# A change to a kernel

A Trainium2 kernel in raw Bass. Each change is traced through the code before it is run; then its result is given, and at the end why.

## The inputs

From the reference program:

~~~python
kernel_name = 'mk_xattn_ffn_d2_seqx_r4_8c0225'
~~~

The reference program's inputs, by name, type and shape:

~~~text
x: float32 [8, 256, 512]
ctx_512: float32 [8, 256, 128]
L0_xattn_Wq: float32 [512, 512]
L0_xattn_Wkv_expand: float32 [1024, 128]
L0_xattn_Wout: float32 [512, 512]
L0_ffn_W1: float32 [2048, 512]
L0_ffn_W2: float32 [512, 2048]
L1_xattn_Wq: float32 [2048, 512]
L1_xattn_w_kc_q: float32 [16, 128, 384]
L1_xattn_w_kc_kv: float32 [16, 128, 128]
L1_xattn_W_qr: float32 [16, 384, 64]
L1_xattn_W_kr: float32 [16, 128, 64]
L1_xattn_Wo: float32 [512, 2048]
L1_ffn_router_w: float32 [8, 512]
L1_ffn_down_w: float32 [8, 16, 512]
L1_ffn_up_w: float32 [8, 512, 16]
~~~

## The kernel

This version passes the check below. Parts that the changes do not touch are left out, as marked.

~~~python
from contextlib import ExitStack
import concourse.bass as bass
from concourse import mybir
F32 = mybir.dt.float32
F32R = mybir.dt.float32r
BF16 = mybir.dt.bfloat16
U32 = mybir.dt.uint32
ALU = mybir.AluOpType
ACT = mybir.ActivationFunctionType
AX = mybir.AxisListType
P = 128
B, S, D = 8, 256, 512
TPB = S // P
TILES = B * TPB
DC = D // P
CTX = 128
DMA = 16
EPS = 1e-5
H0, HD0 = 16, 32
GROUPS = H0 // 4
F = 2048
# ... lines 22 to 25 left out
E, EI = 8, 16
G = E * EI
def products(pe, out, pairs, start=True, stop=True):
    last = None
    for n, (lh, ll, rh, rl) in enumerate(pairs):
        pe.matmul(out, ll, rh, start=start and n == 0, stop=False)
        pe.matmul(out, lh, rl, start=False, stop=False)
        last = pe.matmul(out, lh, rh, start=False, stop=stop and n == len(pairs) - 1)
    return last
def f32(ap):
    return ap.bitcast(F32)
# ... lines 37 to 44 left out
    def sb(self, name, shape, dt=F32):
        return self.stack.enter_context(self.nc.sbuf_tensor(f"{self.phase}_{name}", shape, dt))
    def ps(self, name, shape, dt=F32):
        return self.stack.enter_context(self.nc.psum_tensor(f"{self.phase}_{name}", shape, dt))
    def sem(self, name):
        return self.stack.enter_context(self.nc.semaphore(f"{self.phase}_{name}"))
# ... lines 51 to 57 left out
    def place(self, name, start, shape, dt=F32):
        return self.nc.alloc_sbuf_tensor_at(name, shape, dt, offset=self.offset + start * self.UNIT)[:]
# ... lines 60 to 63 left out
def inverse_deviations(nc, phase, mv, rstd, loads=()):
    with Memory(nc, phase) as m:
        var = m.sb("var", [P, TILES])
        dev = m.sb("dev", [P, TILES])
        sq = m.sb("sq", [P, TILES])
        var_ready, dev_ready = m.sem("var_ready"), m.sem("dev_ready")
        with m.block() as block:
            @block.sync
            def _(sp):
                for dst, src, arrived in loads:
                    sp.dma_start(dst, src).then_inc(arrived, DMA)
# ... lines 75 to 88 left out
            def _(act):
                act.wait_ge(var_ready, 1)
                act.activation(dev[:, :], var[:, :], ACT.Sqrt).then_inc(dev_ready, 1)
# ... lines 92 to 114 left out
        n, hi = self.at0 - skipped, self.hi0 - skipped_hi
# ... lines 116 to 125 left out
def layer0_attention(nc, io, X, mv, rstd, ident, identb, store, w1_raw, w1_in):
    with Memory(nc, "a") as m:
# ... lines 128 to 132 left out
            raw = w.sb("raw", [P, 5 * 1024])
# ... lines 134 to 142 left out
                def _(sp):
                    sp.dma_start(raws[0], io["wq0"].rearrange("(c p) n -> p c n", p=P)).then_inc(w_in[0], DMA)
                    sp.dma_start(raws[1], io["wkv0"]).then_inc(w_in[1], DMA)
                    sp.dma_start(raws[2], io["wo0"].rearrange("(c p) n -> p c n", p=P)).then_inc(w_in[2], DMA)
                    sp.dma_start(identf[:, :], io["ident"]).then_inc(c_in, DMA)
                    sp.dma_start(maskf[:, :], io["mask"]).then_inc(c_in, DMA)
                @block.gpsimd
                def _(pool):
                    pool.wait_ge(c_in, 2 * DMA)
                    pool.tensor_copy(identb[:, :], identf[:, :])
                    pool.tensor_copy(maskb[:, :], maskf[:, :])
                @block.scalar
                def _(act):
                    for g in range(TILES // XG):
                        act.dma_start(X[:, XG * g:XG * g + XG, :],
                                      io["x"].rearrange("(t p) d -> p t d", p=P)[:, XG * g:XG * g + XG, :]
                                      ).then_inc(x_in[g], DMA)
                    for i, hi in enumerate((wq_h, wkv_h, wo_h)):
                        act.wait_ge(w_in[i], DMA)
                        act.activation(hi[:], raws[i], ACT.Copy).then_inc(split_hi, 1)
# ... lines 163 to 178 left out
        yT_h, yT_l = m.sb("yT_h", [P, DC, S], F32R), m.sb("yT_l", [P, DC, S], F32R)
# ... lines 180 to 185 left out
        neg_max = m.sb("neg_max", [P, 8])
        sums, inv0, inv1 = m.sb("sums", [P, 8]), m.sb("inv0", [P, 4]), m.sb("inv1", [P, 4])
# ... lines 188 to 195 left out
        y_ready, v_ready, v_moved = m.sem("y_ready"), m.sem("v_ready"), m.sem("v_moved")
        worked, work_hi, work_free = m.sem("worked"), m.sem("work_hi"), m.sem("work_free")
        stacked = [m.sem(f"stacked{j}") for j in range(4)]
        scored, maxed, exped, normed = m.sem("scored"), m.sem("maxed"), m.sem("exped"), m.sem("normed")
        inverted, normed_pool = m.sem("inverted"), m.sem("normed_pool")
        turned, evac_act, evac_dve = m.sem("turned"), m.sem("evac_act"), m.sem("evac_dve")
        SCALE = float(HD0) ** -0.5
# ... lines 203 to 221 left out
        with m.block() as block:
# ... lines 223 to 249 left out
            def _(pe):
# ... lines 251 to 280 left out
                def piece(step, n, bank, slot, nb, ready):
# ... lines 282 to 315 left out
                    elif kind == "out":
                        if i == 0:
                            pe.wait_ge(work_free, ready)
                        tok = slice(i * P, (i + 1) * P)
# ... lines 320 to 350 left out
            def _(act):
# ... lines 352 to 357 left out
                def exponentials(slot, i, part):
# ... lines 359 to 362 left out
                    for h in range(4):
                        at = part * 4 * P + h * width
                        m_at = part * 4 + h
                        last = act.activation(probs[i % 2][:, at:at + width], src[:, h, :], ACT.Exp,
                                              bias=neg_max[:, m_at:m_at + 1], scale=SCALE,
                                              accum_out=sums[:, m_at:m_at + 1])
# ... lines 369 to 372 left out
                def split(step, n, bank, nb):
                    kind, i, out = kind_of(step), int(step.strip("'")[-1]), work[bank]
                    act.wait_ge(worked, n + 1)
                    if kind == "lnt":
                        hi = act.activation(yT_h[:, :, i * P:(i + 1) * P], out[:, :].rearrange("p (c t) -> p c t", c=DC),
                                            ACT.Copy)
                    elif kind == "proj":
# ... lines 380 to 382 left out
                        hi = act.activation(qk_h[:, :, i, :], out[:, :].rearrange("p (a t) -> p a t", a=2), ACT.Copy)
                    else:
                        hi = act.activation(c_h[:, i, :], out[:, 0:S], ACT.Copy)
# ... lines 386 to 396 left out
                def slots(b, steps, at):
                    for i, slot_steps in enumerate(steps):
                        slot = b * 4 + i
                        todo = [x for x in slot_steps if kind_of(x) in SPLIT0]
                        turned = any(x[0] == "T" for x in slot_steps)
# ... lines 402 to 419 left out
            def _(pool):
                def normalise(slot, i):
                    pool.wait_ge(inverted, slot + 1)
                    p0 = probs[i % 2][:, 0:4 * P].rearrange("p (h k) -> p h k", h=4)
                    pool.tensor_tensor(p0, p0, inv0[:, :].unsqueeze(2).broadcast_to([P, 4, P]), ALU.mult
                                       ).then_inc(normed_pool, 1)
                with pool.Fori(0, B) as b:
                    for i in range(4):
                        normalise(b * 4 + i, i)
            @block.vector
            def _(dve):
                def normalise_y(nb):
                    for t in range(TPB):
                        tile = nb * TPB + t
                        dve.tensor_scalar(y[:, t, :], X[:, bass.ds(tile, 1), :].rearrange("p a d -> p (a d)"),
                                          mv[:, bass.ds(tile, 1), 0:1].rearrange("p a d -> p (a d)"),
                                          rstd[:, bass.ds(tile, 1)], ALU.subtract, ALU.mult).then_inc(y_ready, 1)
# ... lines 437 to 451 left out
                def normalise(slot, i):
                    dve.wait_ge(exped, 2 * slot + 2)
                    dve.reciprocal(inv1[:, :], sums[:, 4:8])
                    dve.drain()
                    p1 = probs[i % 2][:, 4 * P:12 * P].rearrange("p (h k) -> p h k", h=4)
                    for h in range(4):
                        last = dve.tensor_scalar(p1[:, h, :], p1[:, h, :], inv1[:, h:h + 1], None, ALU.mult)
                    last.then_inc(normed, 1)
# ... lines 460 to 462 left out
                def piece(step, n, n_hi, bank, nb):
                    kind, i, out = kind_of(step), int(step.strip("'")[-1]), work[bank]
                    if kind in SPLIT0:
                        dve.wait_ge(work_hi, n_hi + 1)
                        if kind == "lnt":
                            hi = yT_h[:, :, i * P:(i + 1) * P]
                            lo, src = yT_l[:, :, i * P:(i + 1) * P], out[:, :].rearrange("p (c t) -> p c t", c=DC)
                        elif kind == "proj":
                            hi, lo = qk_h[:, :, i, :], qk_l[:, :, i, :]
                            src = out[:, :].rearrange("p (a t) -> p a t", a=2)
                        else:
                            hi, lo, src = c_h[:, i, :], c_l[:, i, :], out[:, 0:S]
# ... lines 475 to 482 left out
                    else:
                        tile = nb * TPB + i
                        xt = X[:, bass.ds(tile, 1), :].rearrange("p a d -> p (a d)")
                        dve.tensor_tensor(xt, xt, out[:, :], ALU.add).then_inc(work_free, 1)
                def new_stats(nb):
                    for i in range(TPB):
                        xt = X[:, bass.ds(nb * TPB + i, 1), :].rearrange("p a d -> p (a d)")
# ... lines 490 to 531 left out
CH = 4
def quantise_weights(nc, w1_raw, w2_raw, w1, w2, mean, w1_in, w2_in):
    with Memory(nc, "bw") as w:
        raw, dst = ([a.rearrange("p c n -> p (c n)").rearrange("p (c n) -> p c n", c=CH) for a in pair]
                    for pair in ((w1_raw, w2_raw), (w1, w2)))
        part, total = w.sb("part", [P, 2, CH]), w.sb("total", [P, 2])
# ... lines 538 to 541 left out
        with w.block() as block:
            @block.gpsimd
            def _(pool):
                pool.memset(ones[:, :], 1.0).then_inc(ones_ready, 1)
# ... lines 546 to 551 left out
            def _(pe):
                pe.wait_ge(ones_ready, 1)
                for i in range(2):
                    pe.wait_ge(summed, i + 1)
                    pe.matmul(all_sums[:, i:i + 1], ones[:, :], total[:, i:i + 1], start=True, stop=True).then_inc(crossed, 1)
            @block.vector
            def _(dve):
                def sums(i):
# ... lines 560 to 586 left out
def layer0_feed_forward(nc, io, X, mv, rstd, identb, store, w1_raw, w1_in, ahead, ahead_in):
    with Memory(nc, "b") as m:
# ... lines 589 to 605 left out
        up = m.ps("up", [P, F])
# ... lines 607 to 610 left out
        upped, silued = m.sem("upped"), m.sem("silued")
        h_scaled, h_rounded, h_quant = m.sem("h_scaled"), m.sem("h_rounded"), m.sem("h_quant")
        h_turned, h_copied, downed, added = m.sem("h_turned"), m.sem("h_copied"), m.sem("downed"), m.sem("added")
        HALF = FC // 2
        def all_steps(eng, step):
            for t in range(-3, 1):
                step(t, t % 2, t)
            with eng.Fori(0, (TILES - 4) // 2) as r:
                step(2 * r + 1, 1, None)
                step(2 * r + 2, 0, None)
            for t in range(TILES - 3, TILES):
                step(t, t % 2, t)
        def has(t, ahead):
            return t is None or 0 <= t + ahead < TILES
        def after(eng, sem, n):
            if not isinstance(n, int) or n > 0:
                eng.wait_ge(sem, n)
        with m.block() as block:
            @block.sync
            def _(sp):
                wq, kcq, wqr, kckv = ahead
                sp.dma_start(kcq, io["kcq"].rearrange("h (c p) k -> p h c k", p=P)).then_inc(ahead_in, DMA)
                sp.dma_start(wqr, io["wqr"].rearrange("h (c p) r -> p h c r", p=P)).then_inc(ahead_in, DMA)
                sp.dma_start(wq, io["wq1"].rearrange("(h k) d -> k h d", k=P)).then_inc(ahead_in, DMA)
                sp.dma_start(kckv, io["kckv"].rearrange("h k d -> k h d")).then_inc(ahead_in, DMA)
            @block.tensor
            def _(pe):
                def step(t, par, at):
# ... lines 639 to 671 left out
            def _(act):
                def step(t, par, at):
# ... lines 674 to 694 left out
            def _(dve):
# ... lines 696 to 700 left out
                def add_output(t, par):
                    dve.wait_ge(downed, t + 1)
                    xt = X[:, bass.ds(t, 1), :].rearrange("p a d -> p (a d)")
# ... lines 704 to 727 left out
                def new_stats(t):
                    xt = X[:, bass.ds(t, 1), :].rearrange("p a d -> p (a d)")
# ... lines 730 to 732 left out
                def step(t, par, at):
# ... lines 734 to 749 left out
def score_weights(nc, A_h, A_l, ahead, ahead_in, ident, loads):
    with Memory(nc, "cw") as w:
        wq, kcq, wqr, _ = ahead
# ... lines 753 to 756 left out
        turned = [w.ps(f"turned{i}", [P, D]) for i in range(4)]
# ... lines 758 to 761 left out
        with w.block() as block:
            @block.sync
            def _(sp):
                for dst, src, arrived in loads[0]:
                    sp.dma_start(dst, src).then_inc(arrived, DMA)
                sp.wait_ge(midT_made, 2)
                for dst, src, arrived in loads[1]:
                    sp.dma_start(dst, src).then_inc(arrived, DMA)
# ... lines 770 to 803 left out
            def _(act):
# ... lines 805 to 808 left out
                for g in range(2):
                    act.wait_ge(mid_made, g + 1)
                    act.activation(mid[:, 2 * g * PB:2 * (g + 1) * PB, :], turned[g][:, :].rearrange("p (h r) -> p h r", r=R1),
                                   ACT.Copy).then_inc(mid_moved, 1)
                for p in range(PAIRS):
                    act.wait_ge(AT_made, p + 1)
                    act.activation(AT[:, p, :], banks[2 + p % 2][:, :], ACT.Copy).then_inc(AT_moved, 1)
# ... lines 816 to 820 left out
            def _(dve):
                for n in range(2 * DC):
                    cols = slice(n // DC * D, (n // DC + 1) * D)
                    dve.wait_ge(A_hi, n + 1)
                    dve.tensor_tensor(A_l[:, n % DC, cols], turned[2 + n % 2][:, :], f32(A_h[:, n % DC, cols]),
                                      ALU.subtract).then_inc(A_lo, 1)
def value_weights(nc, io, kr_h, kr_l, VO_h, VO_l, kckv, wo, wo_in, rope_first):
    with Memory(nc, "cv") as w:
        kr = w.sb("kr", [P, H1 * R1])
        banks = [w.ps(f"bank{i}", [P, D]) for i in range(4)]
        kr_in, made, split_hi, split_lo, kr_hi = (
            w.sem("kr_in"), w.sem("made"), w.sem("split_hi"), w.sem("split_lo"), w.sem("kr_hi"))
        with w.block() as block:
            @block.sync
            def _(sp):
                sp.dma_start(kr[:], io["kr"]).then_inc(kr_in, DMA)
            @block.gpsimd
            def _(pool):
                rope_first(pool)
            @block.tensor
            def _(pe):
                pe.wait_ge(wo_in, DMA)
                for h in range(H1):
                    if h >= 4:
                        pe.wait_ge(split_lo, h - 3)
                    pe.matmul(banks[h % 4][:, :], kckv[:, h, :], wo[:, h, :], start=True, stop=True).then_inc(made, 1)
            @block.scalar
            def _(act):
                act.wait_ge(kr_in, DMA)
                act.activation(kr_h[:, :], kr[:, :], ACT.Copy).then_inc(kr_hi, 1)
                for h in range(H1):
                    act.wait_ge(made, h + 1)
                    act.activation(VO_h[:, h, :], banks[h % 4][:, :], ACT.Copy).then_inc(split_hi, 1)
            @block.vector
            def _(dve):
                dve.wait_ge(kr_hi, 1)
                dve.tensor_tensor(kr_l[:, :], kr[:, :], f32(kr_h[:, :]), ALU.subtract)
                for h in range(H1):
                    dve.wait_ge(split_hi, h + 1)
                    dve.tensor_tensor(VO_l[:, h, :], banks[h % 4][:, :], f32(VO_h[:, h, :]), ALU.subtract
                                      ).then_inc(split_lo, 1)
def layer1_attention(nc, io, X, mv, rstd, ident, store, ahead, ahead_in, expert_raw, expert_in):
    with Memory(nc, "c") as m:
        A_h, A_l = (store.place(name, at, [P, DC, H1 * R1], F32R) for name, at in (("A_h", 18), ("A_l", 22)))
        VO_h, VO_l = (store.place(name, at, [P, H1, D], F32R) for name, at in (("VO_h", 0), ("VO_l", 8)))
        wo, wo_in = store.place("wo1", 8, [P, H1, D]), m.sem("wo_in")
# ... lines 867 to 872 left out
        table_in, ctx_in, kv_ready = m.sem("table_in"), m.sem("ctx_in"), m.sem("kv_ready")
        def make_rope(pool, b, par):
            pool.wait_ge(ctx_in, (b + 1) * DMA)
            pool.tensor_tensor(ctx_raw[:], ctx_raw[:], table[:], ALU.mult)
            pool.drain()
            pool.tensor_tensor(ctx_sum[:], ctx_raw[:, 0:2, :], ctx_raw[:, 2:4, :], ALU.add)
            pool.drain()
            pool.tensor_copy(kv_h[par][:], ctx_sum[:])
            pool.drain()
            pool.tensor_tensor(kv_l[par][:], ctx_sum[:], f32(kv_h[par][:]), ALU.subtract).then_inc(kv_ready, 1)
        def rope_first(pool):
            pool.wait_ge(table_in, DMA)
# ... lines 885 to 892 left out
        yT_h, yT_l = m.sb("yT_h", [P, DC, S], F32R), m.sb("yT_l", [P, DC, S], F32R)
        qk_h, qk_l = m.sb("qk_h", [P, 2 * S], F32R), m.sb("qk_l", [P, 2 * S], F32R)
        own = (slice(0, R1), slice(R1, P))
        neg_max, sums, inv = m.sb("neg_max", [P, 4]), m.sb("sums", [P, 4]), m.sb("inv", [P, 4])
# ... lines 897 to 901 left out
        turn = [m.ps(f"turn{i}", [P, 2 * S]) for i in range(2)]
        bank_a, bank_b = m.ps("bank_a", [P, D]), m.ps("bank_b", [P, D])
        acc = [m.ps(f"acc{i}", [P, D]) for i in range(TPB)]
        y_ready = m.sem("y_ready")
        a_made, a_hi, a_free = m.sem("a_made"), m.sem("a_hi"), m.sem("a_free")
        b_made, b_hi, b_free = m.sem("b_made"), m.sem("b_hi"), m.sem("b_free")
        scored, maxed, exped, normed = m.sem("scored"), m.sem("maxed"), m.sem("exped"), m.sem("normed")
        turned, turn_hi, turn_lo = m.sem("turned"), m.sem("turn_hi"), m.sem("turn_lo")
        outed, added = m.sem("outed"), m.sem("added")
# ... lines 911 to 915 left out
        def b_no(b, slot, what, last=False):
# ... lines 917 to 929 left out
        with m.block() as block:
            @block.sync
            def _(sp):
                for dst, name in zip(expert_raw, ("wd", "wu", "iota")):
                    src = io[name].rearrange("(c p) n -> p c n", p=P) if name == "wd" else io[name]
                    sp.dma_start(dst[:], src).then_inc(expert_in, DMA)
                with sp.Fori(1, B) as b:
                    sp.wait_ge(kv_ready, b)
                    sp.dma_start(ctx_raw[:], io["ctx1"][bass.ds(b, 1), :, :, :].rearrange("b p a s -> p (b a) s")
                                 ).then_inc(ctx_in, DMA)
# ... lines 940 to 950 left out
            def _(pe):
                def transpose_y(b, t):
                    bank, made = ((bank_a, a_made), (bank_b, b_made))[t]
                    pe.wait_ge(y_ready, b * TPB + t + 1)
# ... lines 955 to 964 left out
                def scores(b, p, n_proj):
                    pe.wait_ge(a_free, n_proj + 1)
                    if not first(b * PAIRS + p):
                        pe.wait_ge(exped, b * PAIRS + p)
# ... lines 969 to 976 left out
                def transpose_probs(s, p):
                    pe.wait_ge(normed, s + 1)
                    for k in range(2):
# ... lines 980 to 983 left out
                        last.then_inc(turned, 1)
# ... lines 985 to 993 left out
                def project_out(b, p, n_pv, tiles=range(TPB)):
                    pe.wait_ge(b_free, n_pv + 1)
                    if p == 0 and not first(b):
                        pe.wait_ge(added, b * TPB)
# ... lines 998 to 1041 left out
            def _(act):
                def split_y(t, n):
                    bank, made, hi = ((bank_a, a_made, a_hi), (bank_b, b_made, b_hi))[t]
                    act.wait_ge(made, n + 1)
                    act.activation(yT_h[:, :, t * P:(t + 1) * P], bank[:, :].rearrange("p (c t) -> p c t", c=DC), ACT.Copy
                                   ).then_inc(hi, 1)
                def split_proj(n):
                    act.wait_ge(a_made, n + 1)
                    act.activation(qk_h[:, :], bank_a[:, :], ACT.Copy).then_inc(a_hi, 1)
                def split_context(n):
                    act.wait_ge(b_made, n + 1)
                    act.activation(c_h[:, :], bank_b[:, :], ACT.Copy).then_inc(b_hi, 1)
                def split_probs(s):
                    for k in range(2):
                        act.wait_ge(turned, 2 * s + k + 1)
                        act.activation(pT_h[:, k, :], turn[k][:, :], ACT.Copy).then_inc(turn_hi, 1)
                def exponentials(s, p, h):
                    if h == 0 and (not isinstance(s, int) or s >= 2):
                        act.wait_ge(turned, 2 * s - 2)
                    act.wait_ge(maxed, 2 * s + h + 1)
                    for t in range(TPB):
                        i = 2 * h + t
                        last = act.activation(probs[p % 2][:, i, :], score[h][:, t, :], ACT.Exp, bias=neg_max[:, i:i + 1],
                                              accum_out=sums[:, i:i + 1])
                    if h == 1:
                        last.then_inc(exped, 1)
                def slots(b, par, is_first, is_last):
                    for p in range(PAIRS):
                        s = b * PAIRS + p
                        if p == LASTP and not is_last:
                            split_y(0, a_no(b, p, "lnt"))
                            split_y(1, b_no(b, p, "lnt"))
# ... lines 1074 to 1083 left out
                split_y(0, 0)
                split_y(1, 0)
                split_proj(1)
                all_slots(slots)(act)
                split_probs(B * PAIRS - 1)
                split_context(b_no(B - 1, LASTP, "pv", True) + 1)
            @block.vector
            def _(dve):
                def normalise_y(b):
                    for t in range(TPB):
                        tile = b * TPB + t
                        dve.tensor_scalar(y[:, t, :], X[:, bass.ds(tile, 1), :].rearrange("p a d -> p (a d)"),
                                          mv[:, bass.ds(tile, 1), 0:1].rearrange("p a d -> p (a d)"),
                                          rstd[:, bass.ds(tile, 1)], ALU.subtract, ALU.mult).then_inc(y_ready, 1)
                def split_y(t, n):
                    bank, hi, free = ((bank_a, a_hi, a_free), (bank_b, b_hi, b_free))[t]
                    dve.wait_ge(hi, n + 1)
                    cols = slice(t * P, (t + 1) * P)
                    dve.tensor_tensor(yT_l[:, :, cols], bank[:, :].rearrange("p (c t) -> p c t", c=DC), f32(yT_h[:, :, cols]),
                                      ALU.subtract).then_inc(free, 1)
                def split_proj(n):
                    dve.wait_ge(a_hi, n + 1)
                    dve.tensor_tensor(qk_l[:, :], bank_a[:, :], f32(qk_h[:, :]), ALU.subtract).then_inc(a_free, 1)
                def split_context(n):
                    dve.wait_ge(b_hi, n + 1)
                    dve.tensor_tensor(c_l[:, :], bank_b[:, :], f32(c_h[:, :]), ALU.subtract).then_inc(b_free, 1)
                def split_probs(s):
                    for k in range(2):
                        dve.wait_ge(turn_hi, 2 * s + k + 1)
                        dve.tensor_tensor(pT_l[:, k, :], turn[k][:, :], f32(pT_h[:, k, :]), ALU.subtract).then_inc(turn_lo, 1)
                def maxima(s):
                    for h in range(2):
                        dve.wait_ge(scored, 2 * s + h + 1)
                        dve.tensor_reduce(neg_max[:, 2 * h:2 * h + 2], score[h][:, :, :], AX.X, ALU.max, negate=True
                                          ).then_inc(maxed, 1)
                def normalise(s, p):
                    dve.wait_ge(exped, s + 1)
                    dve.reciprocal(inv[:, :], sums[:, :])
                    dve.drain()
                    for i in range(4):
                        last = dve.tensor_scalar(probs[p % 2][:, i, :], probs[p % 2][:, i, :], inv[:, i:i + 1], None, ALU.mult)
                    last.then_inc(normed, 1)
                def add_output(b):
                    for t in range(TPB):
                        xt = X[:, bass.ds(b * TPB + t, 1), :].rearrange("p a d -> p (a d)")
                        dve.wait_ge(outed, b * TPB + t + 1)
                        dve.tensor_tensor(xt, xt, acc[t][:, :], ALU.add).then_inc(added, 1)
                def new_stats(b, t):
                    xt = X[:, bass.ds(b * TPB + t, 1), :].rearrange("p a d -> p (a d)")
                    tile_stats(dve, xt, stats[:, t, :], new_mv[:, t, :])
                    dve.drain()
                    dve.tensor_copy(mv[:, bass.ds(b * TPB + t, 1), :].rearrange("p a d -> p (a d)"), new_mv[:, t, :])
                def slots(b, par, is_first, is_last):
                    for p in range(PAIRS):
                        s = b * PAIRS + p
                        maxima(s)
                        if p == LASTP and not is_last:
                            split_y(0, a_no(b, p, "lnt"))
                            split_y(1, b_no(b, p, "lnt"))
                        if p > 0 or not is_first:
                            split_probs(s - 1)
                        if p < LASTP:
                            split_proj(a_no(b, p, "proj"))
                        normalise(s, p)
                        if p == LASTP and not is_last:
                            split_proj(a_no(b, p, "proj"))
                        if p == LASTP - 1 and not is_last:
                            normalise_y(b + 1)
                        if p > 0 or not is_first:
                            split_context(b_no(b, p, "pv", is_last))
                        if p == 1 and not is_first:
                            add_output(b - 1)
                        if p in (3, 4) and not is_first:
                            new_stats(b - 1, p - 3)
                normalise_y(0)
                split_y(0, 0)
                split_y(1, 0)
                split_proj(1)
                all_slots(slots)(dve)
                split_probs(B * PAIRS - 1)
                split_context(b_no(B - 1, LASTP, "pv", True) + 1)
                add_output(B - 1)
                dve.drain()
                for t in range(TPB):
# ... lines 1168 to 1334 stand in the diff
        mv = g.sb("mean_var", [P, TILES, 2])
        rstd = g.sb("rstd", [P, TILES])
        ident = g.sb("ident", [P, P])
        identb = g.sb("identb", [P, P], BF16)
        store = Store(nc, g, 28)
        w1_raw = store.place("w1_raw", 0, [P, DC, F])
        ahead = (store.place("wq1", 0, [P, H1, D]), store.place("kcq", 8, [P, H1, 3, P]),
                 store.place("wqr", 14, [P, H1, 3, R1]), store.place("kckv", 26, [P, H1, CTX]))
        w1_in, ahead_in = g.sem("w1_in"), g.sem("ahead_in")
        expert_raw = (g.sb("wd", [P, DC, G + E]), g.sb("wu", [P, D]), g.sb("iota", [P, E]))
        expert_in = g.sem("expert_in")
        layer0_attention(nc, io, X, mv, rstd, ident, identb, store, w1_raw, w1_in)
        layer0_feed_forward(nc, io, X, mv, rstd, identb, store, w1_raw, w1_in, ahead, ahead_in)
        layer1_attention(nc, io, X, mv, rstd, ident, store, ahead, ahead_in, expert_raw, expert_in)
        layer1_experts(nc, out, X, mv, rstd, ident, expert_raw, expert_in)
def arrays(x, ctx_512, L0_xattn_Wq, L0_xattn_Wkv_expand, L0_xattn_Wout, L0_ffn_W1, L0_ffn_W2, L1_xattn_Wq, L1_xattn_w_kc_q,
           L1_xattn_w_kc_kv, L1_xattn_W_qr, L1_xattn_W_kr, L1_xattn_Wo, L1_ffn_router_w, L1_ffn_down_w, L1_ffn_up_w):
    import numpy as np
    c = np.ascontiguousarray
    x, ctx = np.asarray(x), np.asarray(ctx_512)
    def tokens(a):
        return a.reshape(TPB, P, CTX).transpose(1, 0, 2).reshape(P, S)
    wo0 = np.asarray(L0_xattn_Wout).T.reshape(GROUPS, 4, HD0, D).transpose(1, 0, 2, 3).reshape(D, D)
    swapped = np.concatenate([ctx[..., CTX // 2:], ctx[..., :CTX // 2]], -1)
    ctx1 = np.stack([np.stack([tokens(ctx[b]), ctx[b].T, tokens(swapped[b]), swapped[b].T], 1) for b in range(B)])
    inv_freq = np.float32(1.0) / np.float32(10000.0) ** (np.arange(0, CTX, 2, dtype=np.float32) / np.float32(CTX))
    freqs = np.arange(S, dtype=np.float32)[:, None] * inv_freq[None, :]
    sin, cos = np.repeat(np.sin(freqs), 2, axis=-1), np.repeat(np.cos(freqs), 2, axis=-1)
    sin = sin * np.where(np.arange(CTX) < CTX // 2, -1, 1).astype(np.float32)
    table = np.stack([tokens(cos), cos.T, tokens(sin), sin.T], 1).astype(np.float32)
    causal = np.arange(P)[None, :] <= np.arange(P)[:, None]
    return {
        "x": c(x.reshape(B * S, D)),
        "ctxT": c(ctx.reshape(B * S, CTX).T),
# ... lines 1369 to 1371 left out
        "ident": np.eye(P, dtype=np.float32),
        "mask": np.where(causal, 0.0, -2.0 ** 127).astype(np.float32),
# ... lines 1374 to 1383 left out
        "wd": c(np.concatenate([np.asarray(L1_ffn_down_w).reshape(E * EI, D).T, np.asarray(L1_ffn_router_w).T], 1)),
        "wu": c(np.asarray(L1_ffn_up_w).transpose(0, 2, 1).reshape(E * EI, D)),
        "iota": np.tile(np.arange(E, dtype=np.float32), (P, 1)),
    }
def kernel(**inputs):
# ... lines 1389 to 1393 left out
    io = {n: nc.dram_tensor(f"in_{n}", a.shape, mybir.dt.from_np(a.dtype), kind="ExternalInput").ap()
          for n, a in placed.items()}
    out = nc.dram_tensor("out", (B * S, D), F32, kind="ExternalOutput").ap()
    program(nc, io, out)
    r = run_bass_kernel_spmd(nc, [{f"in_{n}": a for n, a in placed.items()}], core_ids=[0])
    return np.asarray(r.results[0]["out"]).reshape(B, S, D)
~~~

## The check

Each version is built for the chip and then run in the instruction-level simulator with its race detector on. The run must end, and the outputs must be finite and agree with the reference within bounds. A version can fail by a data race, a semaphore race, a deadlock, NaN or inf, wrong values, a read of memory that it has not written, or a refusal by the build. The simulator fills memory that was never written with NaN and refuses most reads of bytes that still belong to an earlier tile. The race detector takes semaphore waits and drains, with what follows from them, as order. Queue order serves between TensorE's matmuls and transposes, except in the row-tile case below; on another engine it does not order a compute instruction's write after an earlier compute instruction's read, whatever the distance. It also counts as data races, when nothing orders them, two engines on one PSUM bank and 32-partition quadrant, reads included; two matmuls from different row tiles of one tiling mode into one bank and quadrant; and two Pool instructions in which different Q7 cores both read or both write the same 16 partitions, the cores being counted from each operand's start partition. A wait on an engine's compute instruction covers its earlier compute instructions. Most reads of SBUF or PSUM bytes last written under another tensor's name are refused, padding included.

## Change 1, to the kernel above

~~~diff
--- before.py
+++ after.py
@@ -1168,167 +1168,221 @@
                     new_stats(B - 1, t)
 def layer1_experts(nc, out_dram, X, mv, rstd, ident, expert_raw, expert_in):
     GE, WIDTH = G + E, 256
+    UP = 3
     with Memory(nc, "d") as m:
         wd, wu, iota = expert_raw
         wd_h, wd_l = m.sb("wd_h", [P, DC, WIDTH], F32R), m.sb("wd_l", [P, DC, WIDTH], F32R)
         wu_h, wu_l = m.sb("wu_h", [P, D], F32R), m.sb("wu_l", [P, D], F32R)
-        inverse_deviations(nc, "ds", mv, rstd)
-        y = m.sb("y", [P, TPB, D])
-        yT_h, yT_l = m.sb("yT_h", [P, TPB, DC, P], F32R), m.sb("yT_l", [P, TPB, DC, P], F32R)
-        neg_max, sums = m.sb("neg_max", [P, TPB]), m.sb("sums", [P, TPB])
-        weight, top, index = m.sb("weight", [P, TPB, E]), m.sb("top", [P, TPB, 8]), m.sb("index", [P, TPB, 8], U32)
-        index_f, mask, gate = m.sb("index_f", [P, TPB, 8]), m.sb("mask", [P, TPB, E]), m.sb("gate", [P, TPB, E])
-        act_h = m.sb("act_h", [P, TPB, G])
-        g_h, g_l = m.sb("g_h", [P, TPB * P], F32R), m.sb("g_l", [P, TPB * P], F32R)
+        var, dev, sq = m.sb("var", [P, TILES]), m.sb("dev", [P, TILES]), m.sb("sq", [P, TILES])
+        two = lambda name, shape, dt=F32: [m.sb(f"{name}{i}", shape, dt) for i in range(2)]
+        y = two("y", [P, TPB, D])
+        yT_h, yT_l = two("yT_h", [P, TPB, DC, P], F32R), two("yT_l", [P, TPB, DC, P], F32R)
+        logits, top, index = m.sb("logits", [P, TPB, E]), m.sb("top", [P, TPB, 8]), m.sb("index", [P, TPB, 8], U32)
+        neg_max, index_f = two("neg_max", [P, TPB]), m.sb("index_f", [P, TPB, 2])
+        chosen, mask = m.sb("chosen", [P, TPB, 2, E]), two("mask", [P, TPB, E])
+        weight, sums, gate = two("weight", [P, TPB, E]), two("sums", [P, TPB]), two("gate", [P, TPB, E])
+        act_h = two("act_h", [P, TPB, G])
+        g_h, g_l = two("g_h", [P, TPB * P], F32R), two("g_l", [P, TPB * P], F32R)
         turn = m.ps("turn", [P, TPB, DC, P])
         hidden = [m.ps(f"hidden{i}", [P, TPB, S]) for i in range(2)]
         turn_g = m.ps("turn_g", [P, 4 * P])
-        up = m.ps("up", [P, TPB, D])
-        y_ready, turned, y_hi, y_lo = m.sem("y_ready"), m.sem("turned"), m.sem("y_hi"), m.sem("y_lo")
-        hid, acted, maxed, exped = m.sem("hid"), m.sem("acted"), m.sem("maxed"), m.sem("exped")
-        g_ready, g_turned, g_hi, g_lo = m.sem("g_ready"), m.sem("g_turned"), m.sem("g_hi"), m.sem("g_lo")
+        up = [m.ps(f"up{i}", [P, D]) for i in range(UP)]
+        var_ready, dev_ready, rstd_ready = m.sem("var_ready"), m.sem("dev_ready"), m.sem("rstd_ready")
+        y0_ready, y_ready, turned, y_hi, y_lo = (m.sem(n) for n in ("y0_ready", "y_ready", "turned", "y_hi", "y_lo"))
+        hid, maxed, exped, acted = m.sem("hid"), m.sem("maxed"), m.sem("exped"), m.sem("acted")
+        gated, g_ready, g_turned, g_hi, g_lo = (m.sem(n) for n in ("gated", "g_ready", "g_turned", "g_hi", "g_lo"))
         upped, added, stored = m.sem("upped"), m.sem("added"), m.sem("stored")
-        w_hi, w_lo = m.sem("w_hi"), m.sem("w_lo")
-        def after(eng, sem, n):
-            if not isinstance(n, int) or n > 0:
-                eng.wait_ge(sem, n)
-        def all_steps(eng, step):
-            for b in range(-3, 1):
-                step(b, b % 2, b)
-            with eng.Fori(0, (B - 4) // 2) as r:
-                step(2 * r + 1, 1, None)
-                step(2 * r + 2, 0, None)
-            for b in range(B - 3, B + 1):
-                step(b, b % 2, b)
-        def has(at, ahead):
-            return at is None or 0 <= at + ahead < B
+        wd_hi, wd_lo, wu_hi, wu_lo = m.sem("wd_hi"), m.sem("wd_lo"), m.sem("wu_hi"), m.sem("wu_lo")
+        steps = range(-3, B + 1)
+        def normalise_y(eng, b):
+            for t in range(TPB):
+                tile = b * TPB + t
+                last = eng.tensor_scalar(y[b % 2][:, t, :], X[:, tile, :], mv[:, tile, 0:1], rstd[:, tile:tile + 1],
+                                         ALU.subtract, ALU.mult)
+            return last
         with m.block() as block:
             @block.sync
             def _(sp):
                 dst = out_dram.rearrange("(t p) d -> p t d", p=P)
-                with sp.Fori(0, B) as b:
-                    sp.wait_ge(added, b * TPB + TPB)
-                    sp.dma_start(dst[:, bass.ds(b * TPB, TPB), :], X[:, bass.ds(b * TPB, TPB), :]).then_inc(stored, DMA)
-                sp.wait_ge(stored, B * DMA)
+                for tile in range(TILES):
+                    sp.wait_ge(added, tile + 1)
+                    sp.dma_start(dst[:, tile, :], X[:, tile, :]).then_inc(stored, DMA)
+                sp.wait_ge(stored, TILES * DMA)
             @block.tensor
             def _(pe):
-                def step(b, par, at):
-                    if has(at, 1):
-                        pe.wait_ge(y_lo, b + 2)
-                        if isinstance(b, int) and b == -1:
-                            pe.wait_ge(w_lo, 2)
-                        after(pe, acted, b)
-                        for t in range(TPB):
-                            last = products(pe, hidden[1 - par][:, t, :], [(yT_h[:, t, c, :], yT_l[:, t, c, :], wd_h[:, c, :], wd_l[:, c, :])
+                def hidden_units(b):
+                    pe.wait_ge(y_lo, b + 1)
+                    if b == 0:
+                        pe.wait_ge(wd_lo, 2)
+                    h, l = yT_h[b % 2], yT_l[b % 2]
+                    for t in range(TPB):
+                        last = products(pe, hidden[b % 2][:, t, :], [(h[:, t, c, :], l[:, t, c, :], wd_h[:, c, :], wd_l[:, c, :])
                                                                      for c in range(DC)])
-                        last.then_inc(hid, 1)
-                    if has(at, 2):
-                        pe.wait_ge(y_ready, b + 3)
-                        for t in range(TPB):
-                            for c in range(DC):
-                                last = pe.transpose(turn[:, t, c, :], y[:, t, c * P:(c + 1) * P], ident[:, :])
-                        last.then_inc(turned, 1)
-                    if has(at, -1):
+                    last.then_inc(hid, 1)
+                def expert_out(b):
+                    pe.wait_ge(g_lo, b + 1)
+                    if b == 0:
+                        pe.wait_ge(wu_lo, 1)
+                    for t in range(TPB):
+                        tile, tok = b * TPB + t, slice(t * P, (t + 1) * P)
+                        if tile >= UP:
+                            pe.wait_ge(added, tile - UP + 1)
+                        products(pe, up[tile % UP][:, :], [(g_h[b % 2][:, tok], g_l[b % 2][:, tok], wu_h[:, :], wu_l[:, :])]
+                                 ).then_inc(upped, 1)
+                def turn_gated(b):
+                    pe.wait_ge(g_ready, b + 1)
+                    if b > 0:
                         pe.wait_ge(g_lo, b)
-                        after(pe, added, (b - 1) * TPB)
-                        for t in range(TPB):
-                            tok = slice(t * P, (t + 1) * P)
-                            last = products(pe, up[:, t, :], [(g_h[:, tok], g_l[:, tok], wu_h[:, :], wu_l[:, :])])
-                        last.then_inc(upped, 1)
-                    if has(at, 0):
-                        pe.wait_ge(g_ready, b + 1)
-                        after(pe, g_lo, b)
-                        for t in range(TPB):
-                            last = pe.transpose(turn_g[:, t * P:(t + 1) * P], act_h[:, t, :], ident[:, :])
-                        last.then_inc(g_turned, 1)
-                all_steps(pe, step)
+                    for t in range(TPB):
+                        last = pe.transpose(turn_g[:, t * P:(t + 1) * P], act_h[b % 2][:, t, :], ident[:, :])
+                    last.then_inc(g_turned, 1)
+                def turn_y(b):
+                    if b == 0:
+                        pe.wait_ge(y0_ready, 1)
+                    else:
+                        pe.wait_ge(y_ready, b)
+                        pe.wait_ge(y_lo, b)
+                    for t in range(TPB):
+                        for c in range(DC):
+                            last = pe.transpose(turn[:, t, c, :], y[b % 2][:, t, c * P:(c + 1) * P], ident[:, :])
+                    last.then_inc(turned, 1)
+                for s in steps:
+                    if 0 <= s + 1 < B:
+                        hidden_units(s + 1)
+                    if 0 <= s - 1 < B:
+                        expert_out(s - 1)
+                    if 0 <= s < B:
+                        turn_gated(s)
+                    if 0 <= s + 3 < B:
+                        turn_y(s + 3)
             @block.scalar
             def _(act):
-                def step(b, par, at):
-                    if has(at, 2):
-                        act.wait_ge(turned, b + 3)
-                        act.activation(yT_h[:], turn[:], ACT.Copy).then_inc(y_hi, 1)
-                    if has(at, 0):
-                        act.wait_ge(g_turned, b + 1)
-                        act.activation(g_h[:, :], turn_g[:, 0:TPB * P], ACT.Copy).then_inc(g_hi, 1)
-                    if has(at, 1):
-                        act.wait_ge(maxed, b + 2)
-                        for t in range(TPB):
-                            act.activation(weight[:, t, :], hidden[1 - par][:, t, G:GE], ACT.Exp, bias=neg_max[:, t:t + 1],
-                                           accum_out=sums[:, t:t + 1])
-                        act.drain().then_inc(exped, 1)
-                        act.activation(act_h[:], hidden[1 - par][:, :, 0:G], ACT.Silu).then_inc(acted, 1)
+                def weights(b):
+                    act.wait_ge(maxed, b + 1)
+                    if b >= 2:
+                        act.wait_ge(gated, b - 1)
+                    for t in range(TPB):
+                        act.activation(weight[b % 2][:, t, :], hidden[b % 2][:, t, G:GE], ACT.Exp,
+                                       bias=neg_max[b % 2][:, t:t + 1], accum_out=sums[b % 2][:, t:t + 1])
+                    act.drain().then_inc(exped, 1)
+                def activate(b):
+                    if b >= 2:
+                        act.wait_ge(g_turned, b - 1)
+                    act.activation(act_h[b % 2][:], hidden[b % 2][:, :, 0:G], ACT.Silu).then_inc(acted, 1)
+                def split_gated(b):
+                    act.wait_ge(g_turned, b + 1)
+                    if b >= 2:
+                        act.wait_ge(upped, (b - 1) * TPB)
+                    act.activation(g_h[b % 2][:, :], turn_g[:, 0:TPB * P], ACT.Copy).then_inc(g_hi, 1)
+                def split_y(b):
+                    act.wait_ge(turned, b + 1)
+                    if b >= 2:
+                        act.wait_ge(hid, b - 1)
+                    act.activation(yT_h[b % 2][:], turn[:], ACT.Copy).then_inc(y_hi, 1)
+                act.wait_ge(var_ready, 1)
+                act.activation(dev[:, :], var[:, :], ACT.Sqrt).then_inc(dev_ready, 1)
                 act.wait_ge(expert_in, 3 * DMA)
-                act.activation(wd_h[:, :, GE:WIDTH], wd[:, :, 0:WIDTH - GE], ACT.Copy)
-                act.activation(wd_h[:, :, 0:GE], wd[:], ACT.Copy).then_inc(w_hi, 1)
-                act.activation(wu_h[:], wu[:], ACT.Copy).then_inc(w_hi, 1)
-                all_steps(act, step)
+                act.activation(wd_h[:, :, 0:GE], wd[:], ACT.Copy).then_inc(wd_hi, 1)
+                act.activation(wd_h[:, :, GE:WIDTH], wd[:, :, 0:WIDTH - GE], ACT.Copy).then_inc(wd_hi, 1)
+                for s in steps:
+                    if 0 <= s + 1 < B:
+                        weights(s + 1)
+                        activate(s + 1)
+                    if 0 <= s < B:
+                        split_gated(s)
+                    if 0 <= s + 3 < B:
+                        split_y(s + 3)
+                    if s == -2:
+                        act.activation(wu_h[:], wu[:], ACT.Copy).then_inc(wu_hi, 1)
+            @block.gpsimd
+            def _(pool):
+                def normalise(b):
+                    if b >= 2:
+                        pool.wait_ge(turned, b - 1)
+                    normalise_y(pool, b).then_inc(y_ready, 1)
+                def apply_gates(b):
+                    pool.wait_ge(gated, b + 1)
+                    pool.wait_ge(acted, b + 1)
+                    units = act_h[b % 2][:].rearrange("p t (e i) -> p (t e) i", e=E)
+                    gates = gate[b % 2][:].rearrange("p t e -> p (t e)").unsqueeze(2).broadcast_to([P, TPB * E, EI])
+                    pool.tensor_tensor(units, units, gates, ALU.mult).then_inc(g_ready, 1)
+                pool.wait_ge(rstd_ready, 1)
+                normalise(1)
+                pool.wait_ge(wd_hi, 1)
+                pool.tensor_tensor(wd_l[:, :, 0:GE], wd[:], f32(wd_h[:, :, 0:GE]), ALU.subtract).then_inc(wd_lo, 1)
+                pool.wait_ge(wd_hi, 2)
+                pool.tensor_tensor(wd_l[:, :, GE:WIDTH], wd[:, :, 0:WIDTH - GE], f32(wd_h[:, :, GE:WIDTH]), ALU.subtract
+                                   ).then_inc(wd_lo, 1)
+                for s in steps:
+                    if 0 <= s < B:
+                        apply_gates(s)
+                    if 2 <= s + 4 < B:
+                        normalise(s + 4)
+                    if s == -2:
+                        pool.wait_ge(wu_hi, 1)
+                        pool.tensor_tensor(wu_l[:], wu[:], f32(wu_h[:]), ALU.subtract).then_inc(wu_lo, 1)
             @block.vector
             def _(dve):
-                def normalise_y(b):
-                    after(dve, turned, b)
+                def deviations():
+                    dve.tensor_scalar(var[:, :], mv[:, :, 1], EPS, None, ALU.add).then_inc(var_ready, 1)
+                    dve.wait_ge(dev_ready, 1)
+                    dve.reciprocal(rstd[:, :], dev[:, :])
+                    dve.drain()
+                    dve.tensor_tensor(sq[:, :], rstd[:, :], rstd[:, :], ALU.mult)
+                    dve.drain()
+                    dve.tensor_tensor(sq[:, :], sq[:, :], var[:, :], ALU.mult)
+                    dve.drain()
+                    dve.tensor_scalar(sq[:, :], sq[:, :], -0.5, 1.5, ALU.mult, ALU.add)
+                    dve.drain()
+                    dve.tensor_tensor(rstd[:, :], rstd[:, :], sq[:, :], ALU.mult)
+                    dve.drain().then_inc(rstd_ready, 1)
+                def choose(b):
+                    dve.wait_ge(hid, b + 1)
+                    if b > 0:
+                        dve.wait_ge(exped, b)
+                    dve.tensor_copy(logits[:], hidden[b % 2][:, :, G:GE])
+                    dve.drain()
                     for t in range(TPB):
-                        tile = b * TPB + t
-                        last = dve.tensor_scalar(y[:, t, :], X[:, bass.ds(tile, 1), :].rearrange("p a d -> p (a d)"),
-                                                 mv[:, bass.ds(tile, 1), 0:1].rearrange("p a d -> p (a d)"),
-                                                 rstd[:, bass.ds(tile, 1)], ALU.subtract, ALU.mult)
-                    last.then_inc(y_ready, 1)
+                        dve.max(top[:, t, :], logits[:, t, :])
+                    dve.drain()
+                    dve.tensor_scalar(neg_max[b % 2][:, :], top[:, :, 0], -1.0, None, ALU.mult).then_inc(maxed, 1)
+                    for t in range(TPB):
+                        dve.max_index(index[:, t, :], top[:, t, :], logits[:, t, :])
+                    dve.drain()
+                    dve.tensor_copy(index_f[:], index[:, :, 0:2])
+                    dve.drain()
+                    dve.tensor_tensor(chosen[:], iota[:, :].unsqueeze(1).unsqueeze(1).broadcast_to([P, TPB, 2, E]),
+                                      index_f[:].unsqueeze(3).broadcast_to([P, TPB, 2, E]), ALU.is_equal)
+                    dve.drain()
+                    dve.tensor_tensor(mask[b % 2][:], chosen[:, :, 0, :], chosen[:, :, 1, :], ALU.add)
                 def gates(b):
+                    w, total = weight[b % 2], sums[b % 2]
+                    dve.drain()
                     dve.wait_ge(exped, b + 1)
-                    dve.reciprocal(sums[:, :], sums[:, :])
-                    dve.drain()
-                    for t in range(TPB):
-                        dve.tensor_scalar(weight[:, t, :], weight[:, t, :], sums[:, t:t + 1], None, ALU.mult)
-                    dve.drain()
-                    for t in range(TPB):
-                        dve.max(top[:, t, :], weight[:, t, :])
-                    dve.drain()
-                    for t in range(TPB):
-                        dve.max_index(index[:, t, :], top[:, t, :], weight[:, t, :])
-                    dve.drain()
-                    dve.tensor_copy(index_f[:], index[:])
-                    dve.drain()
-                    for t in range(TPB):
-                        dve.tensor_scalar(mask[:, t, :], iota[:, :], index_f[:, t, 0:1], None, ALU.is_equal)
-                    dve.drain()
-                    for t in range(TPB):
-                        dve.scalar_tensor_tensor(mask[:, t, :], iota[:, :], index_f[:, t, 1:2], mask[:, t, :],
-                                                 ALU.is_equal, ALU.add)
-                    dve.drain()
-                    dve.tensor_tensor(gate[:], mask[:], weight[:], ALU.mult)
-                    dve.drain()
-                    dve.wait_ge(acted, b + 1)
-                    units = act_h[:].rearrange("p t (e i) -> p (t e) i", e=E)
-                    dve.tensor_tensor(units, units, gate[:].rearrange("p t e -> p (t e)").unsqueeze(2).broadcast_to([P, TPB * E, EI]),
-                                      ALU.mult).then_inc(g_ready, 1)
-                def split_weights():
-                    dve.wait_ge(w_hi, 1)
-                    dve.tensor_tensor(wd_l[:, :, GE:WIDTH], wd[:, :, 0:WIDTH - GE], f32(wd_h[:, :, GE:WIDTH]), ALU.subtract)
-                    for n, (lo, raw, hi) in enumerate(((wd_l[:, :, 0:GE], wd, wd_h[:, :, 0:GE]), (wu_l, wu, wu_h))):
-                        dve.wait_ge(w_hi, n + 1)
-                        dve.tensor_tensor(lo[:], raw[:], f32(hi[:]), ALU.subtract).then_inc(w_lo, 1)
-                def step(b, par, at):
-                    if isinstance(b, int) and b == -2:
-                        split_weights()
-                    if has(at, 1):
-                        dve.wait_ge(hid, b + 2)
-                        dve.tensor_reduce(neg_max[:, :], hidden[1 - par][:, :, G:GE], AX.X, ALU.max, negate=True).then_inc(maxed, 1)
-                    if has(at, 2):
-                        dve.wait_ge(y_hi, b + 3)
-                        dve.tensor_tensor(yT_l[:], turn[:], f32(yT_h[:]), ALU.subtract).then_inc(y_lo, 1)
-                    if has(at, 0):
-                        dve.wait_ge(g_hi, b + 1)
-                        dve.tensor_tensor(g_l[:, :], turn_g[:, 0:TPB * P], f32(g_h[:, :]), ALU.subtract).then_inc(g_lo, 1)
-                    if has(at, 3):
-                        normalise_y(b + 3)
-                    if has(at, 1):
-                        gates(b + 1)
-                    if has(at, -1):
-                        dve.wait_ge(upped, b)
-                        for t in range(TPB):
-                            xt = X[:, bass.ds((b - 1) * TPB + t, 1), :].rearrange("p a d -> p (a d)")
-                            dve.tensor_tensor(xt, xt, up[:, t, :], ALU.add).then_inc(added, 1)
-                all_steps(dve, step)
+                    dve.reciprocal(total[:, :], total[:, :])
+                    dve.tensor_tensor(gate[b % 2][:], mask[b % 2][:], w[:], ALU.mult)
+                    dve.drain()
+                    dve.tensor_tensor(gate[b % 2][:], gate[b % 2][:], total[:, :].unsqueeze(2).broadcast_to([P, TPB, E]),
+                                      ALU.mult).then_inc(gated, 1)
+                deviations()
+                normalise_y(dve, 0).then_inc(y0_ready, 1)
+                for s in steps:
+                    if 0 <= s + 2 < B:
+                        b = s + 2
+                        dve.wait_ge(y_hi, b + 1)
+                        dve.tensor_tensor(yT_l[b % 2][:], turn[:], f32(yT_h[b % 2][:]), ALU.subtract).then_inc(y_lo, 1)
+                    if 0 <= s < B:
+                        gates(s)
+                    if 0 <= s + 1 < B:
+                        choose(s + 1)
+                    if 0 <= s - 1 < B:
+                        for tile in range((s - 1) * TPB, s * TPB):
+                            dve.wait_ge(upped, tile + 1)
+                            dve.tensor_tensor(X[:, tile, :], X[:, tile, :], up[tile % UP][:, :], ALU.add).then_inc(added, 1)
+                    if 0 <= s < B:
+                        dve.wait_ge(g_hi, s + 1)
+                        dve.tensor_tensor(g_l[s % 2][:, :], turn_g[:, 0:TPB * P], f32(g_h[s % 2][:, :]), ALU.subtract
+                                          ).then_inc(g_lo, 1)
 def program(nc, io, out):
     with Memory(nc, "g") as g:
         X = g.sb("x", [P, TILES, D])
~~~

### Trace

1. Hunks in order.
 - Tensors: y, yT_h/l, neg_max, mask, weight, sums, gate, act_h and g_h/g_l become pairs. `logits`, `chosen`, `var`, `dev` and `sq` are new. `up` becomes three one-bank tensors.
 - Semaphores: `var_ready`, `dev_ready`, `rstd_ready`, `y0_ready`, `gated` and split `wd_*`/`wu_*` are added. `upped` now counts tiles.
 - `inverse_deviations` moves into the block.
 - SP stores per tile.
 - PE, ACT and DVE loops are unrolled over s = -3..8. PE loses its `acted` wait.
 - Pool takes y for b≥1, the wd/wu low parts and the gate multiply.
 - DVE picks experts from raw logits and applies 1/sum at the end.

2. Space. PSUM: turn is 2·4·128·4 = 4096 B (2 banks), hidden 2, turn_g 1, up 3, giving 8 of 8 banks. It fits exactly, with one bank per `up` tensor. SBUF growth is about 4 KiB for y, 8 KiB for yT, and roughly 3 KiB for act_h and g. X (32 KiB), the store and the phase stay below 208 KiB.

3. Deviations. DVE writes `var` and increments `var_ready`. ACT writes `dev`. DVE waits `dev_ready` and then has a drain between every dependent pair. `dve.drain().then_inc(rstd_ready, 1)` covers rstd for Pool, and DVE's own `normalise_y(dve, 0)` follows that drain. `mv` is input from the earlier phase, as in the old nested call.

4. y buffers. DVE writes y[0] for b=0, and PE waits `y0_ready`. Pool's normalise(1) makes y_ready 1, and turn_y(b) waits `y_ready, b`, which matches because b=0 is not counted. Does normalise(2) overwrite y[0] too early? `pool.wait_ge(turned, b - 1)` is turned≥1, meaning turn_y(0) finished, and that follows DVE's write. For b=7 it is turned≥6, so turn_y(5) is done.

5. turn banks. turn_y(b) waits `y_lo, b`. DVE's subtraction waited `y_hi`, so ACT's read of b-1 is finished too. ACT and DVE reads are separated by y_hi, so they never meet in a bank.

6. hidden banks, where the `acted` wait went. hidden_units(2) writes hidden[0], last read by choose(0), weights(0) and activate(0). PE waits y_lo≥3. DVE issues that at s=0 after choose(0) at s=-1 and after `y_hi`≥3. ACT raises y_hi 3 in split_y(2) at s=-1, after weights(0) and activate(0). In general, split_y(b) at s=b-3 follows activate(b-2) at that same s. A wait on an engine's compute instruction covers its earlier compute instructions, so both readers are ordered. Within one b, choose copies logits before a drain and `maxed`; only then does ACT read the bank. choose(b+1) reads the other bank while ACT runs activate(b).

7. yT pairs. split_y(b) waits hid≥b-1, so hidden_units(b-2) is done. PE had waited y_lo there, so DVE's read of yT_h is also past. yT_l is behind y_hi. For b=2 this needs hid≥1, and hidden(0) is PE's first work at s=-1.

8. ACT and DVE small tensors.
 - weight/sums: weights(b) waits gated≥b-1, the end of gates(b-2).
 - neg_max[b%2]: choose(b) waits exped≥b, so weights(b-2) has read it.
 - exped rides on an ACT drain, covering both accumulators.
 - gate[b%2]: gates(b+2) follows DVE's `g_hi`≥b+1. That comes from g_turned, which comes from g_ready(b), Pool's read.

9. Same-engine order inside choose. Queue order does not cover a write after a read on DVE. logits is read by max_index and followed by drains before the next copy. top and index have drains after their readers. chosen is read by the mask add, and gates or the next choose drains before chosen is rewritten. mask[b%2] is written last in choose(b), and gates(b) opens with `dve.drain()`. gates(b-2), its earlier reader, drains before `gated`. In gates, the reciprocal and mask·w are independent, and a drain precedes the in-place multiply.

10. Shapes. chosen is [P,2,2,8]. iota broadcasts with steps 0,0,1, and index_f with 2,1,0: three free dimensions, which the three-3-D-pattern form holds. The phase already passed [P,2,4,128] operands to `tensor_tensor`. logits is [P,2,8], so max and max_index see eight values as before. Exp is monotone, so the two largest logits name the same experts. mask·exp/sum is the old gate up to rounding.

11. iota has no direct wait on DVE. choose(0) waits hid 1, PE waited wd_lo 2, Pool waited wd_hi 2, and ACT waited `expert_in, 3 * DMA`. That closes it. wu_h reaches PE through wu_hi and wu_lo 1 before expert_out(0).

12. act_h and g. activate(b) waits g_turned≥b-1, so transpose b-2 is done. Pool waits gated and acted ≥b+1, and PE waits g_ready≥b+1. turn_g is rewritten after g_lo≥b. split_gated(2) waits upped≥2, both tiles of batch 0. DVE's g_l inherits that through g_hi.

13. up and X. Tile 3 reuses up[0] and waits added≥1; tile 15 waits added≥13, tile 12's addition. The addition to X tiles of b follows upped, which descends through hid and turned from y_ready(b), so Pool's read of X is past. SP waits added≥tile+1 per tile. `stored` is tested only at its total, 256, so shared completions do no harm.

14. Pool legality. The new operands are all SBUF. tensor_tensor with an F32R output and with a stride-0 broadcast already runs on Pool. tensor_scalar with two fp32 [P,1] scalars is new on this engine; the Trainium skill excludes only PSUM operands and says plain elementwise work is possible but slower. Every operand starts at partition 0, so each core keeps its own 16 partitions. wd_l slices are 136 and 120 wide, matching wd.

15. Deadlock by hand.
 - s=-3: turn_y(0), split_y(0).
 - s=-2: DVE y_lo 1, turn_y(1), split_y(1), Pool normalise(2) on turned 1.
 - s=-1: y_lo 2, hidden(0), choose(0), weights(0), turn_y(2), split_y(2) on hid 1.
 - s=0: y_lo 3, gates(0), hidden(1), choose(1), apply_gates(0), turn_gated(0). ACT weights(1) precedes split_gated(0), and maxed 2 needs hid 2 and exped 1, so g_hi 1 and g_lo 1 follow.
 - s=1: y_hi 4 came from ACT's s=0. gates(1), hidden(2), choose(2), expert_out(0) on g_lo 1, additions 0 and 1, then g_hi 2. Pool's apply_gates(1) follows normalise(4), which needs turned 3, already made.
 - s=2: tile 3 needs added 1, done at s=1.
 - s=8: expert_out(7) needs g_lo 8 from s=7 and added≥13 from DVE's s=7; additions 14 and 15 end it. No cycle appears.

16. Weighing. No fault was found. The riskiest access is PE's rewrite of hidden[b%2] without `acted`, closed by `pe.wait_ge(y_lo, b + 1)` through y_hi. What remains is builder acceptance of Pool tensor_scalar and the double unsqueeze. The forecast is a pass.

Verdict before the run: it passes the check (chance of passing: 86 in 100).

### Result

The version passed the check. It also gave the right result on a Trainium2 chip.

## Why change 1 passed

A near version failed with a data race:

~~~text
RaceCondition: Single-core race (core 0)
READ(d_mask0) without proper synchronization with prior op WRITE(d_mask0) which is DVE instruction #1707, but this READ is only synchronized with DVE instructions through #1706.
Prior Instruction I-8837 : DVE TensorTensor out=[dt.float32@d_mask0_set:[[16, 128], [1, 16]]] in=[dt.float32@d_chosen_set:[[32, 128], [16, 2], [1, 8]], dt.float32@d_chosen_set+8:[[32, 128], [16, 2], [1, 8]]] op=AluOpType.add 
Current Instruction I-8842 : DVE TensorTensor out=[dt.float32@d_gate0_set:[[16, 128], [1, 16]]] in=[dt.float32@d_mask0_set:[[16, 128], [1, 16]], dt.float32@d_weight0_set:[[16, 128], [1, 16]]] op=AluOpType.mult 
~~~

From that version to this one:

~~~diff
--- before.py
+++ after.py
@@ -1358,4 +1358,5 @@
                 def gates(b):
                     w, total = weight[b % 2], sums[b % 2]
+                    dve.drain()
                     dve.wait_ge(exped, b + 1)
                     dve.reciprocal(total[:, :], total[:, :])
~~~

The easiest place to break is the new mask handoff inside DVE. `choose(b)` ends with `dve.tensor_tensor(mask[b % 2][:], chosen[:, :, 0, :], chosen[:, :, 1, :], ALU.add)`, with no increment and no drain after it. `gates(b)` later multiplies `mask[b % 2]` by the weights. The wait `exped, b + 1` does not cover that write: `exped` follows `maxed`, which was raised earlier in `choose`. The wait on `y_hi` also traces back to DVE work before the mask add. The opening `dve.drain()` of `gates` is what closes it.

The near version lacks exactly that drain. Its message names both instructions: I-8837, the add from `d_chosen_set` into `d_mask0_set`, and I-8842, which reads it with `d_weight0_set` into `d_gate0_set`. The write is #1707, and the reader is ordered only through #1706, which fits the drain before the mask add (likely). `mask0` means an even `b`, likely 0.

The deciding rule is in the message and in the Trainium skill's VectorE page: queue order on this engine does not make a read after a write safe.

Other reuses hold through waits: `hidden` through `y_lo` and `y_hi`, `gate` through `g_hi`, `up` through `added`.

The trace in hindsight. The forecast was right. Step 9 decided it: it paired the mask write at the end of `choose(b)` with "gates(b) opens with `dve.drain()`". Step 16 ranked the `hidden` rewrite as riskiest; that path is closed as stated, while the near version broke at the mask.

Recounted and correct: 8 of 8 PSUM banks, the `added` waits of 1 and 13, `stored` at 256, slice widths 136 and 120, and `turned` waits of 1 and 6. 

Step 2's claim that SBUF suffices leans partly on the store's unit, whose line is left out. The result settles the two doubts left in step 16: Pool `tensor_scalar` and the double `unsqueeze` both build and run.

To carry over. When a DVE computation is split into two helpers run at different pipeline steps, check each tensor passed between them for a drain, or a wait that covers the write itself; a semaphore raised before the last write does not cover it.
